# A change to a kernel

A Trainium2 kernel in Tile. Each change is traced through the code before it is run; then its result is given, and at the end why.

## The kernel

This version passes the check below.

~~~python
from contextlib import ExitStack
import numpy as np
import concourse.bass as bass
import concourse.tile as tile
from concourse import mybir
from concourse._compat import with_exitstack
F32 = mybir.dt.float32
U8 = mybir.dt.uint8
AF = mybir.ActivationFunctionType
ALU = mybir.AluOpType
AX = mybir.AxisListType
PSUM = bass.MemoryType.PSUM
P = 128
NT, FT = 8, 16
DI, DS, DC = 32, 16, 4
NQ = 4
NJ = DI * DS // P
DJ = DI // NJ
NG = 4
CG = P // NG
WIN = 8
ROWS = 4
NS = ROWS * P
BAND = 8
GN_EPS = 1e-5
BN_EPS = 1e-5
LN_MIN = 2.0**-6
def _constants(H):
    parts = {}
    neg = np.zeros((NJ, NQ, DJ, NQ, P), np.float32)
    red = np.zeros((P, NQ, NQ, DJ), np.float32)
    gsum = np.zeros((2, NQ, DS, 2, NJ, NQ, DJ), np.float32)
    for q in range(NQ):
        for e in range(DJ):
            neg[:, q, e, q, _state(e)] = -1.0
            red[_state(e), q, q, e] = 1.0
        for g in range(2):
            gsum[g, q, :, g, :, q, :] = 1.0
    parts["neg"] = neg.reshape(P, -1)
    parts["red"] = red.reshape(P, -1)
    parts["gsum"] = gsum.reshape(P, -1)
    parts["group"] = np.kron(np.eye(NG), np.full((CG, CG), 1.0 / CG)).astype(np.float32)
    parts["ident"] = np.eye(P, dtype=np.float32)
    parts["neghalf"] = np.full((P, CG), -0.5, np.float32)
    return _packed(parts)
def _state(e):
    return np.arange(DS) + P - DS if e == DJ - 1 else np.arange(DS) * (DJ - 1) + e
def _bilinear(n):
    m = n // WIN
    at = np.arange(n, dtype=np.float32) * np.float32((m - 1) / (n - 1))
    i0 = np.clip(np.floor(at).astype(np.int32), 0, m - 2)
    return i0, (at - i0.astype(np.float32)).astype(np.float32)
def _segments(n):
    i0, _ = _bilinear(n)
    return [(k, int(np.argmax(i0 == k)), int(np.argmax(i0 == k) + (i0 == k).sum())) for k in range(n // WIN - 1)]
def _upsampling(H):
    iy, fy = _bilinear(H)
    ix, fx = _bilinear(P)
    wx = np.zeros((P // WIN, P), np.float32)
    wx[ix, np.arange(P)] = 1.0 - fx
    wx[ix + 1, np.arange(P)] += fx
    up = np.zeros((2, 4, P // WIN, H // WIN, ROWS, P), np.float32)
    for h in range(H):
        y0, r = divmod(h, WIN)
        for y, f in ((iy[h], 1.0 - fy[h]), (iy[h] + 1, fy[h])):
            if f != 0:
                up[r // ROWS, y - y0 + 1, :, y0, r % ROWS] = f * wx
    return up.reshape(P, -1)
def _packed(parts):
    cols, at = {}, 0
    for name, a in parts.items():
        cols[name] = (at, at + a.shape[1])
        at += a.shape[1]
    return np.ascontiguousarray(np.concatenate(list(parts.values()), axis=1)), cols
def _mamba_layout(w):
    f32 = np.float32
    win, wcv, wx = w["in_proj_w"], w["conv1d_w"], w["x_proj_w"]
    def half(a):
        a = a.reshape(*a.shape[:-2], 2, NQ, NJ, DJ)
        return np.ascontiguousarray(np.swapaxes(a, -3, -2)).reshape(*a.shape[:-4], 2 * P)
    pin = np.zeros((P, NT, DI), f32)
    pcv = np.zeros((P, NT, DI), f32)
    pz = np.zeros((P, NT, DI), f32)
    for t in range(NT):
        pz[t * FT : (t + 1) * FT, t, :] = win[DI:, :].T
        for k in range(DC):
            s = t - (DC - 1) + k
            if s >= 0:
                pin[s * FT : (s + 1) * FT, t, :] = win[:DI, :].T
                pcv[s * FT : (s + 1) * FT, t, :] = wcv[:, 0, k][None, :]
    pdt1 = np.zeros((NJ, NQ, DJ, NJ, NQ, DJ), f32)
    pdt2 = np.zeros((NJ, NQ, DJ, NJ, NQ, DJ), f32)
    pb = np.zeros((NJ, NQ, DJ, NQ, DS), f32)
    pc = np.zeros((NJ, NQ, DJ, NQ, DS), f32)
    alog = np.zeros((NJ, NQ, DJ, NQ, P), f32)
    po = np.zeros((P, NT, DI), f32)
    by_d = wx.reshape(-1, NJ, DJ)
    for q in range(NQ):
        pdt1[:, q, :, :, q, :] = by_d[0][:, :, None, None]
        pdt2[:, q, :, :, q, :] = w["dt_proj_w"][:, 0].reshape(NJ, DJ)[None, None, :, :]
        pb[:, q, :, q, :] = by_d[1 : 1 + DS].transpose(1, 2, 0)
        pc[:, q, :, q, :] = by_d[1 + DS :].transpose(1, 2, 0)
        for e in range(DJ):
            alog[:, q, e, q, _state(e)] = w["A_log"].reshape(NJ, DJ, DS)[:, e, :]
    for t in range(NT):
        po[t * FT : (t + 1) * FT, t, :] = w["out_proj_w"]
    one = np.ones((NT, 1), f32)
    fold, fcols = _packed({"in": half(pin), "cv": half(pcv), "dt1": pdt1.reshape(P, P), "dt2": pdt2.reshape(P, P)})
    keep, kcols = _packed(
        {
            "z": half(pz),
            "xb": pb.reshape(P, -1),
            "xcm": pc.reshape(P, -1),
            "d": half(one * w["D"][None, :])[:P, None],
            "out": half(po).reshape(P, 2, P).transpose(2, 1, 0).reshape(P, -1),
            "conv_b": w["conv_b"][:, None],
            "conv1d_b": half(one * w["conv1d_b"][None, :])[:P, None],
            "dt_b": half(one * w["dt_proj_b"][None, :])[:P, None],
            "gn_w": w["gn_w"][:, None],
            "gn_b": w["gn_b"][:, None],
        }
    )
    return (
        {"conv": _conv_layout(w["conv_w"]), "fold": fold, "alog": alog.reshape(P, -1), "keep": keep},
        {"fold": fcols, "keep": kcols},
    )
def _conv_layout(w):
    return np.ascontiguousarray(w.transpose(1, 2, 3, 0).reshape(P, 9 * P))
def _load_band(nc, pool, src, r0, rows, H):
    xb = pool.tile([P, rows + 2, P + 2], F32, tag="band", name="band")
    lo, hi = max(r0 - 1, 0), min(r0 + rows + 1, H)
    nc.gpsimd.memset(xb[:, :, 0 : P + 2 : P + 1], 0.0)
    if lo == r0:
        nc.gpsimd.memset(xb[:, 0, :], 0.0)
    if hi == r0 + rows:
        nc.gpsimd.memset(xb[:, rows + 1, :], 0.0)
    nc.sync.dma_start(out=xb[:, lo - r0 + 1 : hi - r0 + 1, 1 : P + 1], in_=src[:, lo:hi, :])
    return xb
def _rstd(nc, pool, var, eps, tag):
    v = pool.tile([P, 1], F32, tag=tag + "v", name="rstd_v")
    r = pool.tile([P, 1], F32, tag=tag + "r", name="rstd_r")
    t = pool.tile([P, 1], F32, tag=tag + "t", name="rstd_t")
    nc.vector.tensor_scalar_add(v, var, eps)
    nc.scalar.activation(t, v, AF.Sqrt)
    nc.vector.reciprocal(r, t)
    nc.vector.tensor_tensor(t, r, r, ALU.mult)
    nc.vector.tensor_tensor(t, t, v, ALU.mult)
    nc.vector.tensor_scalar(t, t, -0.5, 1.5, ALU.mult, ALU.add)
    nc.vector.tensor_tensor(r, r, t, ALU.mult)
    return r
def _affine(nc, pool, mean, rstd, gamma, beta, tag):
    s = pool.tile([P, 1], F32, tag=tag + "s", name="aff_s")
    t = pool.tile([P, 1], F32, tag=tag + "b", name="aff_t")
    nc.vector.tensor_tensor(s, rstd, gamma, ALU.mult)
    nc.vector.tensor_tensor(t, mean, s, ALU.mult)
    nc.vector.tensor_tensor(t, beta, t, ALU.subtract)
    return s, t
def _layer_weights(nc, pool, dram, cols, con):
    kc = cols["keep"]
    conv = pool.tile([P, 9, P], F32, tag="conv", name="conv")
    nc.sync.dma_start(out=conv.rearrange("p a b -> p (a b)"), in_=dram["conv"])
    fold = pool.tile([P, cols["fold"]["dt2"][1]], F32, tag="fold", name="fold")
    nc.sync.dma_start(out=fold, in_=dram["fold"])
    keep = pool.tile([P, kc["gn_b"][1]], F32, tag="keep", name="keep")
    nc.sync.dma_start(out=keep, in_=dram["keep"])
    rep = pool.tile([P, NQ, P], F32, tag="rep", name="rep")
    nc.sync.dma_start(out=rep.rearrange("p a b -> p (a b)"), in_=dram["alog"])
    def f(name):
        a, b = cols["fold"][name]
        return fold[:, a:b]
    def k(name):
        a, b = kc[name]
        return keep[:, a:b]
    w_in = pool.tile([P, 2, P], F32, tag="w_in", name="w_in")
    nc.vector.tensor_tensor(w_in.rearrange("p a b -> p (a b)"), f("in"), f("cv"), ALU.mult)
    w_dt = pool.tile([P, P], F32, tag="w_dt", name="w_dt")
    nc.vector.tensor_tensor(w_dt, f("dt1"), f("dt2"), ALU.mult)
    flat = rep.rearrange("p a b -> p (a b)")
    nc.scalar.activation(flat, flat, AF.Exp)
    nc.vector.tensor_tensor(flat, flat, con["neg"], ALU.mult)
    return {
        "conv": conv,
        "in": w_in,
        "z": k("z").rearrange("p (a b) -> p a b", a=2),
        "dt": w_dt,
        "rep": rep,
        "xb": k("xb"),
        "xcm": k("xcm"),
        "d": k("d"),
        "out": k("out").rearrange("p (a b) -> p a b", a=2),
        "conv_b": k("conv_b"),
        "conv1d_b": k("conv1d_b"),
        "dt_b": k("dt_b"),
        "gn_w": k("gn_w"),
        "gn_b": k("gn_b"),
    }
SPAN = NT - 1
BAND_AT = -22.0
CONV_AT = (-12.75, -12.7, -11.6, -11.5, -11.35, -11.25, -11.2, -11.05, -10.85)
TURN_AT = -10.5
IN_AT = (-10.0, -9.75, -9.65, -9.05)
SILU_AT = -8.52
BC_AT = (-8.25, -7.45)
DT_AT = (-7.85, -6.7)
SOFTPLUS_AT = -5.62
PROD_AT = -6.85
OWN_AT = (-6.3, -5.8)
U_AT, OWN_U_AT = -5.0, -4.3
STORE_AT = -4.15
LOAD_AT, INJECT_AT = -3.7, -1.8
REP_AT = -1.2
SUM_AT = 0.35
D_AT = (1.25, 4.2)
V_AT = (3.79, 7.39)
OUT_AT, STATS_AT, KEEP_AT = 7.9, 12.5, 13.85
def _mamba(tc, src, w, con, dst, scratch, stats, H):
    nc = tc.nc
    ctx = ExitStack()
    bandp = ctx.enter_context(tc.tile_pool(name="bandp", bufs=2))
    seq = ctx.enter_context(tc.tile_pool(name="seq", bufs=2))
    tmp = ctx.enter_context(tc.tile_pool(name="tmp", bufs=2))
    st = ctx.enter_context(tc.tile_pool(name="st", bufs=1))
    ps_set = ctx.enter_context(tc.tile_pool(name="ps_set", bufs=3, space=PSUM))
    ps_y = ctx.enter_context(tc.tile_pool(name="ps_y", bufs=1, space=PSUM))
    ps_one = ctx.enter_context(tc.tile_pool(name="ps_one", bufs=1, space=PSUM))
    red = con["red"].rearrange("p (q d) -> p q d", q=NQ)
    gsum = con["gsum"].rearrange("p (g d) -> p g d", g=2)
    ntile = H // ROWS
    live = {}
    bands = {}
    def one():
        return ps_one.tile([P, NS], F32, tag="one", name="one")
    def band(k):
        b, r0 = divmod(k * ROWS, H)
        bands[k * ROWS // BAND] = _load_band(nc, bandp, src[b], r0, BAND, H)
    def conv(k, tap):
        if tap == 0:
            live[k] = {"py": one(), "band": bands[k * ROWS // BAND]}
        xb, py = live[k]["band"], live[k]["py"]
        r = (k * ROWS) % BAND
        kh, kw = divmod(tap, 3)
        nc.tensor.matmul(
            py.rearrange("p (r w) -> p r w", r=ROWS),
            lhsT=w["conv"][:, tap, :],
            rhs=xb[:, r + kh : r + kh + ROWS, kw : kw + P],
            start=(tap == 0),
            stop=(tap == 8),
        )
        if tap == 8:
            yc = live[k]["yc"] = tmp.tile([P, NS], F32, tag="yc", name="yc")
            nc.scalar.activation(yc, py, AF.Identity, bias=w["conv_b"])
    def turn(k):
        s = live[k]
        p = one()
        for r in range(ROWS):
            nc.tensor.transpose(p[:, r * P : (r + 1) * P], s["yc"][:, r * P : (r + 1) * P], con["ident"])
        s["y"] = tmp.tile([P, NS], F32, tag="y", name="y")
        nc.scalar.copy(s["y"], p)
    def project(k, i, g):
        s = live[k]
        if (i, g) == (0, 0):
            s["xc"] = seq.tile([P, 2, NS], F32, tag="xc", name="xc")
            s["zs"] = seq.tile([P, 2, NS], F32, tag="zs", name="zs", bufs=3)
        p = one()
        nc.tensor.matmul(p, lhsT=w[("in", "z")[i]][:, g, :], rhs=s["y"], start=True, stop=True)
        if i == 0:
            nc.scalar.activation(s["xc"][:, g, :], p, AF.Identity, bias=w["conv1d_b"])
        else:
            nc.scalar.copy(s["zs"][:, g, :], p)
    def silu(k):
        for name in ("xc", "zs"):
            nc.scalar.activation(live[k][name], live[k][name], AF.Silu)
    def step(k, g):
        s = live[k]
        if g == 0:
            s["dt"] = seq.tile([P, 2, NS], F32, tag="dt", name="dt")
        p = one()
        nc.tensor.matmul(p, lhsT=w["dt"], rhs=s["xc"][:, g, :], start=True, stop=True)
        nc.scalar.activation(s["dt"][:, g, :], p, AF.Identity, bias=w["dt_b"])
    def softplus(k):
        nc.scalar.activation(live[k]["dt"], live[k]["dt"], AF.Softplus)
    def scaled(k):
        s = live[k]
        u = s["u"] = seq.tile([P, 2, NS], F32, tag="u", name="u")
        nc.gpsimd.tensor_tensor(u, s["dt"], s["xc"], ALU.mult)
    def store(k):
        s = live[k]
        su = s["su"] = scratch.tile([NT, DJ, NJ, NS], F32, tag="su", name="su")
        for g in range(2):
            for j in range(NJ):
                nc.sync.dma_start(
                    out=su[g * NQ : (g + 1) * NQ, :, j, :].rearrange("q e s -> (q e) s"),
                    in_=s["u"][j * NQ * DJ : (j + 1) * NQ * DJ, g, :],
                )
        sb = s["sb"] = scratch.tile([NT - 1, DS, 2, NS], F32, tag="sb", name="sb")
        for i, at in enumerate((0, DS)):
            nc.sync.dma_start(
                out=sb[:, :, i].rearrange("t n s -> (t n) s"), in_=s["bc"][at : at + P - DS, i, :]
            )
    def inout(k, i):
        s = live[k]
        if i == 0:
            s["bc"] = tmp.tile([P, 2, NS], F32, tag="bc", name="bc")
        p = one()
        for g in range(2):
            nc.tensor.matmul(
                p[g * NQ * DS : (g + 1) * NQ * DS, :],
                lhsT=w[("xb", "xcm")[i]],
                rhs=s["xc"][:, g, :],
                start=True,
                stop=True,
            )
        nc.scalar.copy(s["bc"][:, i, :], p)
    def product(k):
        s = live[k]
        s["prod"] = tmp.tile([P, NS], F32, tag="prod", name="prod")
        nc.gpsimd.tensor_tensor(s["prod"], s["bc"][:, 0, :], s["bc"][:, 1, :], ALU.mult)
    def own(k, g):
        s = live[k]
        if g == 0:
            s["t1"] = seq.tile([P, 2, NS], F32, tag="t1", name="t1")
        p = one()
        nc.tensor.matmul(p, lhsT=gsum[:, g, :], rhs=s["prod"], start=True, stop=True)
        nc.scalar.copy(s["t1"][:, g, :], p)
    def own_u(k):
        s = live[k]
        nc.gpsimd.tensor_tensor(s["t1"], s["t1"], s["u"], ALU.mult)
        nc.scalar.activation(s["xc"], s["xc"], AF.Copy, scale=w["d"])
        nc.gpsimd.tensor_tensor(s["t1"], s["t1"], s["xc"], ALU.add)
    def load(k, t):
        s = live[k]
        n = P - DS
        ur = s["ur", t] = st.tile([P, NJ, NS], F32, tag="ur", name="ur", bufs=3)
        u = s["su"][t]
        nc.sync.dma_start(out=ur[:n], in_=u[: DJ - 1].unsqueeze(0).to_broadcast([DS, DJ - 1, NJ, NS]))
        nc.sync.dma_start(out=ur[n:], in_=u[DJ - 1].unsqueeze(0).to_broadcast([DS, NJ, NS]))
        m = s["bc", t] = st.tile([P, 2, NS], F32, tag="bcr", name="bcr", bufs=5)
        b = s["sb"][t]
        nc.sync.dma_start(out=m[:n], in_=b.unsqueeze(1).to_broadcast([DS, DJ - 1, 2, NS]))
        nc.sync.dma_start(out=m[n:], in_=b)
    def inject(k, t):
        s = live[k]
        b = s["h", t] = st.tile([P, NJ, NS], F32, tag="h", name="h", bufs=4)
        nc.gpsimd.tensor_tensor(b, s["ur", t], s["bc", t][:, 0].unsqueeze(1).to_broadcast([P, NJ, NS]), ALU.mult)
    def decay(k, t):
        s = live[k]
        g, q = divmod(t, NQ)
        a = s["a", t] = [ps_set.tile([P, 2, NS], F32, tag="set", name="set") for _ in range(2)]
        for j in range(NJ):
            r = slice(j * NQ * DJ, (j + 1) * NQ * DJ)
            nc.tensor.matmul(
                a[j // 2][:, j % 2, :],
                lhsT=w["rep"][r, q, :],
                rhs=s["dt"][r, g, :],
                start=True,
                stop=True,
                tile_position=(r.start, 0),
            )
        for x in a:
            nc.scalar.activation(x, x, AF.Exp)
    def token(k, t, jp):
        s = live[k]
        if jp == 0:
            s["r", t] = st.tile([P, NJ, NS], F32, tag="r", name="r", bufs=2)
        pt = s["a", t][jp]
        js = slice(2 * jp, 2 * jp + 2)
        nc.vector.tensor_tensor(pt, pt, s["h", t - 1][:, js, :], ALU.mult)
        nc.vector.tensor_tensor(
            s["r", t][:, js, :], pt, s["bc", t - 1][:, 1].unsqueeze(1).to_broadcast([P, 2, NS]), ALU.mult
        )
        if t < NT - 1:
            nc.vector.tensor_tensor(s["h", t][:, js, :], pt, s["h", t][:, js, :], ALU.add)
    def through(k, g):
        s = live[k]
        s["ys", g] = ps_y.tile([P, NS], F32, tag="ys", name="ys")
        nc.tensor.matmul(s["ys", g], lhsT=con["ident"], rhs=s["t1"][:, g, :], start=True, stop=False)
    def gather(k, t):
        s = live[k]
        g, q = divmod(t, NQ)
        r = s.pop(("r", t))
        for j in range(NJ):
            a = j * NQ * DJ
            nc.tensor.matmul(
                s["ys", g][a : a + NQ * DJ, :],
                lhsT=red[:, q, :],
                rhs=r[:, j, :],
                start=False,
                stop=(q == NQ - 1),
                tile_position=(0, a),
            )
    def gate(k, g):
        s = live[k]
        v = s["v", g] = seq.tile([P, NS], F32, tag=f"v{g}", name="v")
        nc.vector.tensor_tensor(v, s["ys", g], s["zs"][:, g, :], ALU.mult)
    def out(k):
        s = live[k]
        po = ps_y.tile([P, NS], F32, tag="ys", name="po")
        for r in range(ROWS):
            for g in range(2):
                nc.tensor.matmul(
                    po[:, r * P : (r + 1) * P],
                    lhsT=s["v", g][:, r * P : (r + 1) * P],
                    rhs=w["out"][:, g, :],
                    start=(g == 0),
                    stop=(g == 1),
                )
        o = s["o"] = tmp.tile([P, NS], F32, tag="o", name="o")
        nc.scalar.copy(o, po)
    def spread(k):
        nc.vector.bn_stats(stats[:, k // ntile, k % ntile, :], live[k]["o"])
    def keep(k):
        b, r0 = divmod(k * ROWS, H)
        nc.sync.dma_start(
            out=dst[b][:, r0 : r0 + ROWS, :].rearrange("p r w -> p (r w)"), in_=live.pop(k)["o"]
        )
    todo = []
    def put(k, at, f, *args):
        todo.append((k * SPAN + at, len(todo), f, (k, *args)))
    for k in range(len(src) * ntile):
        if k * ROWS % BAND == 0:
            put(k, BAND_AT, band)
        for tap in range(9):
            put(k, CONV_AT[tap], conv, tap)
        put(k, TURN_AT, turn)
        for n in range(4):
            put(k, IN_AT[n], project, *divmod(n, 2))
        put(k, SILU_AT, silu)
        for i in range(2):
            put(k, BC_AT[i], inout, i)
        for g in range(2):
            put(k, DT_AT[g], step, g)
        put(k, SOFTPLUS_AT, softplus)
        put(k, PROD_AT, product)
        put(k, U_AT, scaled)
        for g in range(2):
            put(k, OWN_AT[g], own, g)
        put(k, OWN_U_AT, own_u)
        put(k, STORE_AT, store)
        for t in range(NT - 1):
            put(k, LOAD_AT + t, load, t)
            put(k, INJECT_AT + t, inject, t)
        for t in range(1, NT):
            put(k, REP_AT + t, decay, t)
            for jp in range(2):
                put(k, t - 1 + jp / 2, token, t, jp)
            put(k, SUM_AT + t, gather, t)
        for g in range(2):
            put(k, D_AT[g], through, g)
            put(k, V_AT[g], gate, g)
        put(k, OUT_AT, out)
        put(k, STATS_AT, spread)
        put(k, KEEP_AT, keep)
    E = mybir.EngineType
    with tc.manual_schedule(engines={E.PE, E.Activation, E.DVE, E.Pool, E.SP}):
        for _, _, f, args in sorted(todo, key=lambda x: x[:2]):
            f(*args)
    ctx.close()
def _norm(nc, sp, pp, w, con, stats, b):
    mv = sp.tile([P, 2], F32, tag=f"mv{b}", name="mv")
    nc.vector.bn_aggr(mv, stats[:, b].rearrange("p a b -> p (a b)"))
    pm = pp.tile([P, 1], F32, tag="one", name="pm")
    nc.tensor.matmul(pm, lhsT=con["group"], rhs=mv[:, 0:1], start=True, stop=True)
    mean = sp.tile([P, 1], F32, tag=f"mean{b}", name="mean")
    nc.vector.tensor_copy(mean, pm)
    dev = sp.tile([P, 1], F32, tag=f"dev{b}", name="dev")
    nc.vector.tensor_tensor(dev, mv[:, 0:1], mean, ALU.subtract)
    nc.vector.tensor_tensor(dev, dev, dev, ALU.mult)
    nc.vector.tensor_tensor(dev, dev, mv[:, 1:2], ALU.add)
    pv = pp.tile([P, 1], F32, tag="one", name="pv")
    nc.tensor.matmul(pv, lhsT=con["group"], rhs=dev, start=True, stop=True)
    rstd = _rstd(nc, sp, pv, GN_EPS, f"gn{b}")
    return _affine(nc, sp, mean, rstd, w["gn_w"], w["gn_b"], f"gn{b}")
def _gates(tc, src, w, con, y, stats, wm, b1, up, dst, H):
    nc = tc.nc
    B = len(src)
    nh, nw = H // WIN, P // WIN
    npair = nw // 2
    with tc.tile_pool(name="dg", bufs=2) as dp, tc.tile_pool(name="dg1", bufs=1) as sp, tc.tile_pool(
        name="ps_t", bufs=2, space=PSUM
    ) as pst, tc.tile_pool(name="ps_g", bufs=1, space=PSUM) as psg:
        norm = [_norm(nc, sp, psg, w, con, stats, b) for b in range(B)]
        weights = sp.tile([P, nh, ROWS * P], F32, tag="up", name="up")
        nc.sync.dma_start(out=weights.rearrange("p y n -> p (y n)"), in_=up)
        hidden = []
        for b in range(B):
            h = sp.tile([CG, nh + 3, nw], F32, tag=f"hid{b}", name="hid")
            nc.gpsimd.memset(h, 0.0)
            hidden.append(h)
        order = [(b, y0) for b in range(B) for y0 in range(nh)]
        live = {at: {} for at in order}
        def by_row(a, windows=True):
            if windows:
                return a.rearrange("p x r w -> p r x w")
            return a.rearrange("p r (x w) -> p r x w", x=nw)
        def load(b, y0):
            s = live[b, y0]
            rows = slice(y0 * WIN, (y0 + 1) * WIN)
            s["g"] = dp.tile([P, WIN, P], F32, tag="g", name="g", bufs=4)
            nc.sync.dma_start(out=s["g"], in_=y[b][:, rows, :])
            s["xr"] = dp.tile([P, WIN, P], F32, tag="xr", name="xr", bufs=4)
            nc.sync.dma_start(out=s["xr"], in_=src[b][:, rows, :])
        def residual(b, y0):
            s = live[b, y0]
            g, xr = s.pop("g"), s.pop("xr")
            nc.scalar.activation(g, g, AF.Silu, bias=norm[b][1], scale=norm[b][0])
            s["x"] = dp.tile([P, nw, WIN, WIN], F32, tag="x1", name="x1", bufs=14)
            nc.gpsimd.tensor_tensor(by_row(s["x"]), by_row(xr, False), by_row(g, False), ALU.add)
        def turn(b, y0):
            s = live[b, y0]
            x = s["x"].rearrange("p x r w -> p (x r w)")
            pt = pst.tile([P, npair, P], F32, tag="pt", name="pt")
            for k in range(npair):
                nc.tensor.transpose(pt[:, k, :], x[:, k * P : (k + 1) * P], con["ident"])
            s["xt"] = dp.tile([P, npair, P], F32, tag="xt", name="xt")
            nc.vector.tensor_copy(s["xt"], pt)
            s["xq"] = dp.tile([P, npair, P], F32, tag="xq", name="xq")
            nc.scalar.activation(s["xq"], pt, AF.Square)
            sq = dp.tile([P, nw, WIN * WIN], F32, tag="sq", name="sq")
            nc.scalar.activation(sq.rearrange("p x r -> p (x r)"), x, AF.Square)
            s["nsq"] = dp.tile([P, nw], F32, tag="nsq", name="nsq")
            nc.vector.tensor_reduce(s["nsq"], sq, AX.X, ALU.add)
            nc.vector.tensor_scalar_mul(s["nsq"], s["nsq"], -0.5)
        def density(b, y0):
            s = live[b, y0]
            xt, xq, nsq = s.pop("xt"), s.pop("xq"), s.pop("nsq")
            pg = psg.tile([P, 2, 512], F32, tag="pg", name="pg")
            tiles = [(a, a * P // 2, g * CG) for g in range(NG) for a in range(2)]
            for a, pa, c0 in tiles:
                nc.tensor.matmul(
                    pg[c0 : c0 + CG, a, : npair * CG],
                    lhsT=con["neghalf"][pa : pa + P // 2, :],
                    rhs=xq[pa : pa + P // 2, :, c0 : c0 + CG],
                    start=True,
                    stop=False,
                )
            for k in range(npair):
                for a, pa, c0 in tiles:
                    xg = xt[pa : pa + P // 2, k, c0 : c0 + CG]
                    nc.tensor.matmul(
                        pg[c0 : c0 + CG, a, k * CG : (k + 1) * CG],
                        lhsT=xg,
                        rhs=xg,
                        start=False,
                        stop=(k == npair - 1),
                    )
            kk = s["kk"] = dp.tile([P, 2, npair, CG], F32, tag="kk", name="kk", bufs=3)
            nc.vector.tensor_tensor(
                kk,
                pg[:, :, : npair * CG].rearrange("p a (k d) -> p a k d", k=npair),
                nsq.rearrange("p (k a) -> p a k", a=2).unsqueeze(3).to_broadcast([P, 2, npair, CG]),
                ALU.add,
            )
            nc.gpsimd.tensor_scalar_min(kk, kk, 0.0)
            nc.scalar.activation(kk, kk, AF.Exp)
        def total(b, y0):
            s = live[b, y0]
            s["den"] = dp.tile([P, 2, npair], F32, tag="den", name="den")
            nc.vector.tensor_reduce(s["den"], s.pop("kk"), AX.X, ALU.add)
        def hide(b, y0):
            p = psg.tile([CG, nw], F32, tag="one", name="ph")
            nc.tensor.matmul(
                p, lhsT=wm["w1"], rhs=live[b, y0].pop("den").rearrange("p a k -> p k a"), start=True, stop=True
            )
            nc.scalar.activation(hidden[b][:, y0 + 1, :], p, AF.Relu, bias=b1, scale=1.0 / CG)
        def gate(b, y0):
            s = live[b, y0]
            p = psg.tile([P, P], F32, tag="one", name="pz")
            h = hidden[b][:, y0 : y0 + 4, :].rearrange("p y x -> p (y x)")
            for a in range(0, P, P // 2):
                nc.tensor.matmul(p[a : a + P // 2, :], lhsT=h, rhs=wm["w2"], start=True, stop=False)
                nc.tensor.matmul(p[a : a + P // 2, :], lhsT=wm["one"], rhs=wm["b2"], start=False, stop=True)
            s["e"] = dp.tile([P, P], F32, tag="e", name="e")
            nc.scalar.activation(s["e"], p, AF.Exp, scale=-1.0)
        def gain(b, y0):
            e = live[b, y0]["e"]
            nc.vector.tensor_scalar_add(e, e, 1.0)
            nc.vector.reciprocal(e, e)
            nc.vector.tensor_scalar_add(e, e, 0.5)
        def spread(b, y0):
            s = live[b, y0]
            pu = s["pu"] = pst.tile([P, 2 * ROWS, P], F32, tag="pt", name="pu")
            for n in range(2):
                q = slice(n * P // 2, (n + 1) * P // 2)
                nc.tensor.matmul(
                    pu[:, n * ROWS : (n + 1) * ROWS, :].rearrange("p r w -> p (r w)"),
                    lhsT=s["e"][q, :],
                    rhs=weights[q, y0, :],
                    start=True,
                    stop=True,
                )
        def apply(b, y0):
            s = live[b, y0]
            o = s["o"] = dp.tile([P, WIN, P], F32, tag="o", name="o")
            nc.vector.tensor_tensor(by_row(o, False), by_row(s["pu"], False), by_row(s["x"]), ALU.mult)
        def keep(b, y0):
            nc.sync.dma_start(out=dst[b][:, y0 * WIN : (y0 + 1) * WIN, :], in_=live.pop((b, y0))["o"])
        N = len(order)
        stages = ((0, turn), (1, density), (2, total), (3, hide), (5, gate), (6, gain), (6, spread), (7, apply), (7, keep))
        E = mybir.EngineType
        with tc.manual_schedule(engines={E.PE, E.Activation, E.DVE, E.Pool, E.SP}):
            for n in range(-6, N + 8):
                if n % 2 == 0:
                    for m in range(max(n + 4, 0), min(n + 6, N)):
                        load(*order[m])
                    for m in range(max(n + 2, 0), min(n + 4, N)):
                        residual(*order[m])
                for lag, stage in stages:
                    if 0 <= n - lag < N:
                        stage(*order[n - lag])
def _basic_block(tc, src, y, norm, x3, w1, w2, bn, out, B, H):
    nc = tc.nc
    pairs = BAND // 2
    with tc.tile_pool(name="bb", bufs=1) as cp, tc.tile_pool(name="bband", bufs=2) as bp, tc.tile_pool(
        name="ps_c", bufs=2, space=PSUM
    ) as pp:
        def combined():
            return bp.tile([P, 4, pairs, P + 2], F32, tag="comb", name="comb")
        bnc = cp.tile([P, 4], F32, tag="bnc", name="bnc")
        nc.sync.dma_start(out=bnc, in_=bn)
        ws = []
        for n, wd in enumerate((w1, w2)):
            room = [combined().rearrange("p a b c -> p (a b c)")[:, : 9 * P] for _ in range(2)]
            wt, sg = room
            nc.sync.dma_start(out=wt, in_=wd)
            nc.scalar.activation(sg, wt, AF.Sign)
            nc.vector.tensor_tensor(sg, sg, wt, ALU.subtract)
            nc.vector.tensor_tensor(wt, wt, sg, ALU.add)
            u = cp.tile([P, 4, 3, P], F32, tag=f"u{n}", name=f"u{n}")
            g = wt.rearrange("p (k t c) -> p k t c", k=3, t=3)
            half = sg.rearrange("p (k t c) -> p k t c", k=3, t=3)
            nc.vector.tensor_copy(u[:, 0:4:3], g[:, 0:3:2])
            nc.vector.tensor_tensor(half[:, 0], g[:, 0], g[:, 2], ALU.add)
            nc.vector.tensor_tensor(u[:, 1], half[:, 0], g[:, 1], ALU.add)
            nc.vector.tensor_tensor(u[:, 2], half[:, 0], g[:, 1], ALU.subtract)
            nc.vector.tensor_scalar_mul(u[:, 1:3], u[:, 1:3], 0.5)
            ws.append(u)
        Y = cp.tile([P, B, H, P], F32, tag="Y", name="Y")
        room = []
        for n in range(3):
            room.append(cp.tile([P, BAND + 2, P + 2], F32, tag=f"band{n}", name="band"))
            nc.gpsimd.memset(room[n][:, :, 0 : P + 2 : P + 1], 0.0)
        bands = [(b, r0) for b in range(B) for r0 in range(0, H, BAND)]
        def span(k):
            r0 = bands[k][1]
            return room[k % 3], 1 if r0 == 0 else 0, BAND + 1 if r0 + BAND == H else BAND + 2
        def border(k):
            xb, lo, hi = span(k)
            if lo == 1:
                nc.gpsimd.memset(xb[:, 0, :], 0.0)
            if hi == BAND + 1:
                nc.gpsimd.memset(xb[:, BAND + 1, :], 0.0)
        def combine(k):
            xb = span(k)[0]
            v = combined()
            d = [xb[:, n : n + BAND - 1 : 2, :] for n in range(4)]
            for i, (m, n, op) in enumerate(((0, 2, ALU.subtract), (1, 2, ALU.add), (2, 1, ALU.subtract), (1, 3, ALU.subtract))):
                nc.gpsimd.tensor_tensor(v[:, i], d[m], d[n], op)
            return v
        def conv(u, v, b, r0, stats):
            m = pp.tile([P, 4, pairs, P], F32, tag="m", name="m")
            for i in (1, 2, 0, 3):
                for kw in range(3):
                    nc.tensor.matmul(
                        m[:, i],
                        lhsT=u[:, i, kw, :],
                        rhs=v[:, i, :, kw : kw + P],
                        start=(kw == 0),
                        stop=(kw == 2),
                    )
            m1 = bp.tile([P, pairs, P], F32, tag="m1", name="m1")
            nc.scalar.copy(m1, m[:, 1])
            rows = Y[:, b, r0 : r0 + BAND, :]
            y0, y1 = rows[:, 0:BAND:2, :], rows[:, 1:BAND:2, :]
            nc.vector.tensor_tensor(y0, m1, m[:, 2], ALU.add)
            nc.vector.tensor_tensor(y1, m1, m[:, 2], ALU.subtract)
            nc.vector.tensor_tensor(y0, y0, m[:, 0], ALU.add)
            nc.vector.tensor_tensor(y1, y1, m[:, 3], ALU.subtract)
            for n in range(BAND // ROWS):
                nc.vector.bn_stats(
                    stats[:, (b * H + r0) // ROWS + n, :],
                    rows[:, n * ROWS : (n + 1) * ROWS, :].rearrange("p r w -> p (r w)"),
                )
        def affine(stats, n):
            mv = cp.tile([P, 2], F32, tag=f"mv{n}", name="mv")
            nc.vector.bn_aggr(mv, stats.rearrange("p a b -> p (a b)"))
            rstd = _rstd(nc, cp, mv[:, 1:2], BN_EPS, f"bn{n}")
            return _affine(nc, cp, mv[:, 0:1], rstd, bnc[:, 2 * n : 2 * n + 1], bnc[:, 2 * n + 1 : 2 * n + 2], f"bn{n}")
        def rest():
            return bp.tile([P, BAND + 2, P], F32, tag="xs", name="xs")
        def convolve(u, load, make, n):
            stats = cp.tile([P, B * H // ROWS, 6], F32, tag="st", name="st")
            v = {}
            for k in range(-3, len(bands)):
                for ahead, f in ((3, load), (2, make)):
                    if 0 <= k + ahead < len(bands):
                        f(k + ahead)
                if 0 <= k + 1 < len(bands):
                    v[k + 1] = combine(k + 1)
                if k >= 0:
                    conv(u, v.pop(k), *bands[k], stats)
            return affine(stats, n)
        rests = {}
        def load(k):
            b, r0 = bands[k]
            xb, lo, hi = span(k)
            rows = slice(r0 - 1 + lo, r0 - 1 + hi)
            border(k)
            nc.sync.dma_start(out=xb[:, lo:hi, 1 : P + 1], in_=y[b][:, rows, :])
            rests[k] = rest()[:, lo:hi, :]
            nc.sync.dma_start(out=rests[k], in_=src[b][:, rows, :])
        def residual(k):
            b, r0 = bands[k]
            xb, lo, hi = span(k)
            x = xb[:, lo:hi, 1 : P + 1]
            nc.scalar.activation(x, x, AF.Silu, bias=norm[b][1], scale=norm[b][0])
            nc.gpsimd.tensor_tensor(x, x, rests.pop(k), ALU.add)
            nc.scalar.dma_start(out=x3[b][:, r0 : r0 + BAND, :], in_=xb[:, 1 : BAND + 1, 1 : P + 1])
        s1, t1 = convolve(ws[0], load, residual, 0)
        def normalised(k):
            b, r0 = bands[k]
            hb, lo, hi = span(k)
            border(k)
            if lo == 0:
                nc.gpsimd.tensor_copy(hb[:, 0:2, 1 : P + 1], span(k - 1)[0][:, BAND : BAND + 2, 1 : P + 1])
                lo = 2
            nc.scalar.activation(
                hb[:, lo:hi, 1 : P + 1], Y[:, b, r0 + lo - 1 : r0 + hi - 1, :], AF.Relu, bias=t1, scale=s1
            )
        s2, t2 = convolve(ws[1], lambda k: None, normalised, 1)
        for k, (b, r0) in enumerate(bands):
            if k % 2 == 0:
                xr = rest()[:, :BAND, :]
            else:
                xr = combined().rearrange("p a b c -> p (a b c)")[:, : BAND * P].rearrange("p (r w) -> p r w", r=BAND)
            nc.sync.dma_start(out=xr, in_=x3[b][:, r0 : r0 + BAND, :])
            nc.vector.scalar_tensor_tensor(xr, Y[:, b, r0 : r0 + BAND, :], s2, xr, ALU.mult, ALU.add)
            nc.scalar.activation(xr, xr, AF.Relu, bias=t2)
            nc.scalar.dma_start(out=out[b, :, r0 : r0 + BAND, :], in_=xr)
@with_exitstack
def _program(ctx, tc, d, cols, out):
    nc = tc.nc
    B, _, H, _ = d["x"].shape
    dram = ctx.enter_context(tc.tile_pool(name="dram", bufs=1, space=bass.MemoryType.DRAM))
    x2 = [dram.tile([P, H, P], F32, tag=f"x2_{b}", name=f"x2_{b}") for b in range(B)]
    x3 = [dram.tile([P, H, P], F32, tag=f"x3_{b}", name=f"x3_{b}") for b in range(B)]
    scratch = ctx.enter_context(tc.tile_pool(name="scratch", bufs=3, space=bass.MemoryType.DRAM))
    npool = ctx.enter_context(tc.tile_pool(name="norm", bufs=1))
    with tc.tile_pool(name="const", bufs=1) as cp, tc.tile_pool(name="wts", bufs=1) as wp:
        cc = cols["const"]
        ct = cp.tile([P, cc["neghalf"][1]], F32, tag="ct", name="ct")
        nc.sync.dma_start(out=ct, in_=d["const"])
        con = {k: ct[:, a:b] for k, (a, b) in cc.items()}
        w1 = cp.tile([P, CG], F32, tag="w1", name="w1")
        nc.sync.dma_start(out=w1, in_=d["w1t"])
        w2 = cp.tile([CG, 2 * P + P // 2], F32, tag="w2", name="w2")
        nc.sync.dma_start(out=w2, in_=d["w2b"])
        b1 = cp.tile([CG, 1], F32, tag="b1", name="b1")
        nc.sync.dma_start(out=b1, in_=d["b1"])
        wm = {"w1": w1, "w2": w2[:, :P], "b2": w2[:, P : 2 * P], "one": w2[:, 2 * P :]}
        y = [dram.tile([P, H, P], F32, tag=f"y_{b}", name=f"y_{b}") for b in range(B)]
        def layer(src, n):
            w = _layer_weights(nc, wp, {k: d[f"L{n}_{k}"] for k in ("conv", "fold", "alog", "keep")}, cols[n], con)
            stats = wp.tile([P, B, H // ROWS, 6], F32, tag="stats", name="stats")
            _mamba(tc, src, w, con, y, scratch, stats, H)
            return w, stats
        x = [d["x"][b] for b in range(B)]
        w, stats = layer(x, 0)
        _gates(tc, x, w, con, y, stats, wm, b1, d["up"], x2, H)
        w, stats = layer(x2, 2)
        with tc.tile_pool(name="ps_n", bufs=1, space=PSUM) as pp:
            norm = [_norm(nc, npool, pp, w, con, stats, b) for b in range(B)]
    _basic_block(tc, x2, y, norm, x3, d["L3_w1"], d["L3_w2"], d["L3_bn"], out, B, H)
def _host_layout(inputs):
    x = np.ascontiguousarray(inputs["x"])
    dev, cols = {"x": x}, {}
    dev["const"], cols["const"] = _constants(x.shape[2])
    for n in (0, 2):
        pre = f"L{n}_conv_"
        arrays, cols[n] = _mamba_layout({k[len(pre) :]: np.asarray(v) for k, v in inputs.items() if k.startswith(pre)})
        dev.update({f"L{n}_{k}": v for k, v in arrays.items()})
    dev["w1t"] = np.ascontiguousarray(np.asarray(inputs["L1_conv_w1"]).T)
    w2b = np.zeros((CG, 2 * P + P // 2), np.float32)
    w2b[:, :P] = np.asarray(inputs["L1_conv_w2"]).T
    w2b[0, P : 2 * P] = np.asarray(inputs["L1_conv_b2"])
    w2b[:, 2 * P :] = 1.0
    dev["w2b"] = w2b
    dev["b1"] = np.ascontiguousarray(np.asarray(inputs["L1_conv_b1"])[:, None])
    dev["up"] = _upsampling(x.shape[2])
    for k in ("w1", "w2"):
        dev[f"L3_{k}"] = _conv_layout(np.asarray(inputs[f"L3_conv_{k}"]))
    dev["L3_bn"] = np.ascontiguousarray(
        np.stack([np.asarray(inputs[f"L3_conv_{k}"]) for k in ("gamma1", "beta1", "gamma2", "beta2")], axis=1)
    )
    return dev, cols
def kernel(**inputs):
    import concourse.bacc as _bacc
    from concourse.bass_utils import run_bass_kernel_spmd as _run
    dev, cols = _host_layout(inputs)
    nc = _bacc.Bacc("TRN2", target_bir_lowering=False, num_devices=1)
    arrays, aps = {}, {}
    for name, a in dev.items():
        arrays[f"in_{name}_dram"] = a
        aps[name] = nc.dram_tensor(f"in_{name}_dram", a.shape, mybir.dt.from_np(a.dtype), kind="ExternalInput").ap()
    out = nc.dram_tensor("out_0_dram", dev["x"].shape, F32, kind="ExternalOutput").ap()
    with tile.TileContext(nc) as tc:
        _program(tc, aps, cols, out)
    r = _run(nc, [arrays], core_ids=[0])
    return r.results[0]["out_0_dram"]
~~~

## The check

Each version is built for the chip and then run in the instruction-level simulator with its race detector on. The run must end, and the outputs must be finite and agree with the reference within bounds. A version can fail by a data race, a semaphore race, a deadlock, NaN or inf, wrong values, a read of memory that it has not written, or a refusal by the build. The simulator fills memory that was never written with NaN and refuses most reads of bytes that still belong to an earlier tile. Tile gives a tile its slot at its first write; tiles of one tag take their slots in the order in which the code first writes them, while other ready work may be reordered; a deadlock over slots is found when the kernel is built.

## Change 1, to the kernel above

~~~diff
--- before.py
+++ after.py
@@ -478,7 +478,7 @@
     with tc.tile_pool(name="dg", bufs=2) as dp, tc.tile_pool(name="dg1", bufs=1) as sp, tc.tile_pool(
         name="ps_t", bufs=2, space=PSUM
     ) as pst, tc.tile_pool(name="ps_g", bufs=1, space=PSUM) as psg:
-        norm = [_norm(nc, sp, psg, w, con, stats, b) for b in range(B)]
+        norm = {}
         weights = sp.tile([P, nh, ROWS * P], F32, tag="up", name="up")
         nc.sync.dma_start(out=weights.rearrange("p y n -> p (y n)"), in_=up)
         hidden = []
@@ -503,7 +503,7 @@
             s = live[b, y0]
             g, xr = s.pop("g"), s.pop("xr")
             nc.scalar.activation(g, g, AF.Silu, bias=norm[b][1], scale=norm[b][0])
-            s["x"] = dp.tile([P, nw, WIN, WIN], F32, tag="x1", name="x1", bufs=14)
+            s["x"] = dp.tile([P, nw, WIN, WIN], F32, tag="x1", name="x1", bufs=15)
             nc.gpsimd.tensor_tensor(by_row(s["x"]), by_row(xr, False), by_row(g, False), ALU.add)
         def turn(b, y0):
             s = live[b, y0]
@@ -515,15 +515,17 @@
             nc.vector.tensor_copy(s["xt"], pt)
             s["xq"] = dp.tile([P, npair, P], F32, tag="xq", name="xq")
             nc.scalar.activation(s["xq"], pt, AF.Square)
-            sq = dp.tile([P, nw, WIN * WIN], F32, tag="sq", name="sq")
-            nc.scalar.activation(sq.rearrange("p x r -> p (x r)"), x, AF.Square)
-            s["nsq"] = dp.tile([P, nw], F32, tag="nsq", name="nsq")
-            nc.vector.tensor_reduce(s["nsq"], sq, AX.X, ALU.add)
+            s["sq"] = dp.tile([P, nw, WIN * WIN], F32, tag="sq", name="sq")
+            nc.scalar.activation(s["sq"].rearrange("p x r -> p (x r)"), x, AF.Square)
+        def norms(b, y0):
+            s = live[b, y0]
+            s["nsq"] = dp.tile([P, nw], F32, tag="nsq", name="nsq", bufs=3)
+            nc.vector.tensor_reduce(s["nsq"], s.pop("sq"), AX.X, ALU.add)
             nc.vector.tensor_scalar_mul(s["nsq"], s["nsq"], -0.5)
-        def density(b, y0):
-            s = live[b, y0]
-            xt, xq, nsq = s.pop("xt"), s.pop("xq"), s.pop("nsq")
-            pg = psg.tile([P, 2, 512], F32, tag="pg", name="pg")
+        def gram(b, y0):
+            s = live[b, y0]
+            xt, xq = s.pop("xt"), s.pop("xq")
+            pg = s["pg"] = psg.tile([P, 2, 512], F32, tag="pg", name="pg")
             tiles = [(a, a * P // 2, g * CG) for g in range(NG) for a in range(2)]
             for a, pa, c0 in tiles:
                 nc.tensor.matmul(
@@ -543,6 +545,9 @@
                         start=False,
                         stop=(k == npair - 1),
                     )
+        def distance(b, y0):
+            s = live[b, y0]
+            pg, nsq = s.pop("pg"), s.pop("nsq")
             kk = s["kk"] = dp.tile([P, 2, npair, CG], F32, tag="kk", name="kk", bufs=3)
             nc.vector.tensor_tensor(
                 kk,
@@ -551,26 +556,32 @@
                 ALU.add,
             )
             nc.gpsimd.tensor_scalar_min(kk, kk, 0.0)
+        def density(b, y0):
+            kk = live[b, y0]["kk"]
             nc.scalar.activation(kk, kk, AF.Exp)
         def total(b, y0):
             s = live[b, y0]
             s["den"] = dp.tile([P, 2, npair], F32, tag="den", name="den")
             nc.vector.tensor_reduce(s["den"], s.pop("kk"), AX.X, ALU.add)
         def hide(b, y0):
-            p = psg.tile([CG, nw], F32, tag="one", name="ph")
+            s = live[b, y0]
+            s["ph"] = psg.tile([CG, nw], F32, tag="one", name="ph")
             nc.tensor.matmul(
-                p, lhsT=wm["w1"], rhs=live[b, y0].pop("den").rearrange("p a k -> p k a"), start=True, stop=True
+                s["ph"], lhsT=wm["w1"], rhs=s.pop("den").rearrange("p a k -> p k a"), start=True, stop=True
             )
-            nc.scalar.activation(hidden[b][:, y0 + 1, :], p, AF.Relu, bias=b1, scale=1.0 / CG)
+        def hide_relu(b, y0):
+            nc.scalar.activation(hidden[b][:, y0 + 1, :], live[b, y0].pop("ph"), AF.Relu, bias=b1, scale=1.0 / CG)
         def gate(b, y0):
             s = live[b, y0]
-            p = psg.tile([P, P], F32, tag="one", name="pz")
+            p = s["pz"] = psg.tile([P, P], F32, tag="two", name="pz")
             h = hidden[b][:, y0 : y0 + 4, :].rearrange("p y x -> p (y x)")
             for a in range(0, P, P // 2):
                 nc.tensor.matmul(p[a : a + P // 2, :], lhsT=h, rhs=wm["w2"], start=True, stop=False)
                 nc.tensor.matmul(p[a : a + P // 2, :], lhsT=wm["one"], rhs=wm["b2"], start=False, stop=True)
+        def gate_exp(b, y0):
+            s = live[b, y0]
             s["e"] = dp.tile([P, P], F32, tag="e", name="e")
-            nc.scalar.activation(s["e"], p, AF.Exp, scale=-1.0)
+            nc.scalar.activation(s["e"], s.pop("pz"), AF.Exp, scale=-1.0)
         def gain(b, y0):
             e = live[b, y0]["e"]
             nc.vector.tensor_scalar_add(e, e, 1.0)
@@ -595,14 +606,32 @@
         def keep(b, y0):
             nc.sync.dma_start(out=dst[b][:, y0 * WIN : (y0 + 1) * WIN, :], in_=live.pop((b, y0))["o"])
         N = len(order)
-        stages = ((0, turn), (1, density), (2, total), (3, hide), (5, gate), (6, gain), (6, spread), (7, apply), (7, keep))
+        stages = (
+            (3, density),
+            (6, hide_relu),
+            (8, gate_exp),
+            (1, norms),
+            (2, distance),
+            (0, turn),
+            (4, total),
+            (9, gain),
+            (10, apply),
+            (10, keep),
+            (1, gram),
+            (7, gate),
+            (5, hide),
+            (9, spread),
+        )
         E = mybir.EngineType
         with tc.manual_schedule(engines={E.PE, E.Activation, E.DVE, E.Pool, E.SP}):
-            for n in range(-6, N + 8):
+            for n in range(-6, N + 11):
                 if n % 2 == 0:
                     for m in range(max(n + 4, 0), min(n + 6, N)):
                         load(*order[m])
                     for m in range(max(n + 2, 0), min(n + 4, N)):
+                        b = order[m][0]
+                        if b not in norm:
+                            norm[b] = _norm(nc, sp, psg, w, con, stats, b)
                         residual(*order[m])
                 for lag, stage in stages:
                     if 0 <= n - lag < N:
@@ -690,14 +719,16 @@
         def convolve(u, load, make, n):
             stats = cp.tile([P, B * H // ROWS, 6], F32, tag="st", name="st")
             v = {}
-            for k in range(-3, len(bands)):
-                for ahead, f in ((3, load), (2, make)):
-                    if 0 <= k + ahead < len(bands):
-                        f(k + ahead)
-                if 0 <= k + 1 < len(bands):
-                    v[k + 1] = combine(k + 1)
-                if k >= 0:
-                    conv(u, v.pop(k), *bands[k], stats)
+            E = mybir.EngineType
+            with tc.manual_schedule(engines={E.PE, E.Activation, E.DVE, E.Pool, E.SP}):
+                for k in range(-3, len(bands)):
+                    for ahead, f in ((3, load), (2, make)):
+                        if 0 <= k + ahead < len(bands):
+                            f(k + ahead)
+                    if 0 <= k + 1 < len(bands):
+                        v[k + 1] = combine(k + 1)
+                    if k >= 0:
+                        conv(u, v.pop(k), *bands[k], stats)
             return affine(stats, n)
         rests = {}
         def load(k):
@@ -714,7 +745,7 @@
             x = xb[:, lo:hi, 1 : P + 1]
             nc.scalar.activation(x, x, AF.Silu, bias=norm[b][1], scale=norm[b][0])
             nc.gpsimd.tensor_tensor(x, x, rests.pop(k), ALU.add)
-            nc.scalar.dma_start(out=x3[b][:, r0 : r0 + BAND, :], in_=xb[:, 1 : BAND + 1, 1 : P + 1])
+            nc.sync.dma_start(out=x3[b][:, r0 : r0 + BAND, :], in_=xb[:, 1 : BAND + 1, 1 : P + 1])
         s1, t1 = convolve(ws[0], load, residual, 0)
         def normalised(k):
             b, r0 = bands[k]
~~~

### Trace

1. Hunks in order.
   - `_gates`: `norm = {}` replaces the eager list of `_norm` calls.
   - `x1` goes from 14 to 15 buffers.
   - `turn` loses the reduction to a new `norms`; `nsq` gets 3 buffers.
   - `density` splits into `gram` (PE, tag "pg"), `distance` (DVE, Pool) and `density` (ACT Exp).
   - `hide` splits into a matmul and `hide_relu`; `ph` keeps tag "one".
   - `gate` splits into matmuls and `gate_exp`; `pz` moves to a new PSUM tag "two".
   - The stage table gets new lags and order, and the loop runs to `N + 11`. `_norm` is called inside the manual schedule just before `residual`, using `psg` tag "one".
   - `convolve` is wrapped in a manual schedule. The x3 store moves from the ACT queue to the SP queue.

2. PSUM space. `pt` is [P, 8, 128] F32 = 4 KiB, 2 banks, two buffers: 4 banks. "pg" takes 2 banks, "one" 1 and "two" 1. The sum is 8, and the Trainium skill's page on PSUM gives 8 banks per partition. The `_mamba` pools closed at `ctx.close()`, so it fits exactly. One extra `x1` buffer adds 4 KiB; the large per-partition items come to about 60 KiB for `x1`, 32 KiB for `g` and `xr`, 24 KiB for `xt`, `xq` and `sq`, some 15 KiB of smaller tiles, about 20 KiB of weights and constants, plus 2 KiB per `nh` for `up`. Even at nh=16 this stays well below 208 KiB.

3. Does each slot rotate without waiting on a later instruction of the same iteration? Take n=12.
   - `kk`: `distance(10)` allocates before `total(8)` frees; 8, 9 and 10 are live, 3 buffers.
   - `nsq`: `norms(11)` comes before `distance(10)`; two live of three.
   - `sq`: `norms(11)` reads before `turn(12)` writes.
   - `pg`: `distance(10)` reads before `gram(11)` writes.
   - `xt`, `xq`: 11 and 12 are live, and `gram(11)` frees 11 before `turn(13)`.
   - `den`: `total(8)` and then `hide(7)`; two live.
   - `e`: `gate_exp(4)` with `e(3)` live until `spread(3)`; two live.
   - `two`: `gate_exp(4)` precedes `gate(5)`.
   - `pt`: the previous `pt` is read before `turn(12)` takes a slot; `apply(2)`, which reads the previous `pu`, is written before `spread(3)`.
   - `x1`: from `apply(2)` to `residual(15)` is 14 tiles of 15.
   All of these rotate within the stage table.

4. Does `gate` see hidden rows too early? `gate(y0)` runs at n=y0+7 and reads `hidden[b][:, y0 : y0 + 4, :]`, which is grid rows y0-1 to y0+2. `hide_relu(y0+1)` runs at n=y0+7, earlier in the table. `hide_relu(y0+2)` runs at n=y0+8, one iteration late, so row y0+2 still holds the memset zero. The weights decide: `up[r // ROWS, y - y0 + 1, ...]` with y equal to `iy[h]` or `iy[h] + 1`. Position h*(m-1)/(8m-1) for h=8*y0+7 is below y0+1, so y is at most y0+1 and slot 3 has weight zero. The gate for row y0+2 is finite (hidden 0, then bias, Exp, reciprocal), so it contributes exactly 0. Values are unharmed.

5. End of loop: the last n is N+10, and `apply(N-1)` at lag 10 needs n=N+9, which is covered. `norm[b]` is filled before `residual` uses it, and `_gates` does not pass it on.

6. The moved `_norm` shares tag "one" (one buffer) with `ph`. For b=0 it runs at n=-2, since `range(max(n + 2, 0), ...)` first holds 0 there; no `ph` exists yet, so that call is clean.

7. For b=1, `order[m][0]` becomes 1 at m=nh. For even nh this is at n=nh-2. With nh=16 that is n=14. At n=13, `hide(8)` (lag 5) wrote `ph(8)` in "one". Its reader `hide_relu(8)` has lag 6, so it is written at n=14 in the stages loop, after the `_norm` call of the same n. With nh=8 the same holds: `hide(0)` at n=5, the norm at n=6, `hide_relu(0)` at n=6, again after it.

8. Who waits for whom at n=14? `_norm` issues `pm = pp.tile([P, 1], F32, tag="one", name="pm")` and the PE matmul into it. The sole slot belongs to `ph(8)` until `hide_relu` has read it. `mean` needs `pm`, `dev` follows, then the `pv` matmul, then in `_rstd` `nc.vector.tensor_scalar_add(v, var, eps)` and `nc.scalar.activation(t, v, AF.Sqrt)`. That Sqrt is on ACT.

9. Can ACT pass the Sqrt to reach `hide_relu(8)`? The whole loop lies in `tc.manual_schedule` with Activation among its engines, so ACT keeps the written order: Sqrt, the two Silu of `residual(16)` and `residual(17)` (which also need norm[1]), `density(11)`, `hide_relu(8)`. The page on PSUM also describes the ScalarE queue as strict FIFO. Thus `hide_relu(8)` waits for the Sqrt, the Sqrt for `pv`, `pv` for `pm`, and `pm` for `hide_relu(8)`. This is a closed cycle. In the earlier code norms came before the loop and `ph` was read inside `hide`, so no such tile was open.

10. What does the cycle need? A second image, and nh large enough that a `hide` ran at n=nh-3, so nh of 8 or more for b=1. The shapes of `x` are not printed, so B and H are not certain. The per-image lists, the tags `f"hid{b}"` and the lazy test `if b not in norm` speak for B above 1. `Y` takes B*H*512 bytes, which with about 58 KiB beside it admits B=2 at H=128. With B=1 the cycle would not form.

11. `convolve`: `combine(k+1)` allocates "comb" while v(k) is live; two buffers suffice, as `conv(k-1)` freed the older one an iteration before. `rest()` holds k+3 and k+2, two buffers, and `residual(k+2)` frees the older one. Band k+3 overwrites room k%3, whose last reader `combine(k)` ran one iteration earlier. The x3 store on SP waits for `residual(k+2)`, whose loads were issued earlier on SP, so no cycle arises. A DMA store from SBUF to DRAM on SP is legal.

12. Weighing: the stage splits, row skew, bank count and convolution order hold. The one fault is the lazy `_norm` sharing the single "one" slot with `ph`, which now stays open across iterations. Given a second image of 8 or more window rows, it is certain on every schedule and would be met at build time as a slot deadlock. The forecast is a deadlock; the remaining doubt is the unprinted batch size and height.

Verdict before the run: it deadlocks (chance of passing: 22 in 100).

### Result

The version deadlocked.

~~~text
DeadlockException: Deadlock detected!
Tile keep_22551 (needed by I-22552, InstDMACopy from kernel.py::165) is waiting for a slot of tag 'keep' (without tag= or offset=, a tile's tag is its name) of pool 'wts' (bufs=1); all of that tag's slots are held by keep_86.
Tile pm_20089 (needed by I-20090, InstMatmult from kernel.py::462) is waiting for a slot of tag 'one' of pool 'ps_g' (bufs=1); all of that tag's slots are held by ph_20074.
If the tiles on a line above must be live at the same time, raise bufs= for their tag or give some of them another tag.
  line 836, in kernel: with tile.TileContext(nc) as tc:
~~~

## Trying a fix

Steps 7 to 9 found this fault. In the message's second line, `pm_20089` is the `_norm` tile of the second image and `ph_20074` the `hide` tile whose `hide_relu` is written later. The first line, tag 'keep' of 'wts', likely follows: `_affine` still needs `keep_86`.

~~~diff
--- before.py
+++ after.py
@@ -607,7 +607,11 @@
             nc.sync.dma_start(out=dst[b][:, y0 * WIN : (y0 + 1) * WIN, :], in_=live.pop((b, y0))["o"])
         N = len(order)
+        def prepare(b, y0):
+            if b not in norm:
+                norm[b] = _norm(nc, sp, psg, w, con, stats, b)
         stages = (
             (3, density),
             (6, hide_relu),
+            (-4, prepare),
             (8, gate_exp),
             (1, norms),
@@ -630,7 +634,4 @@
                         load(*order[m])
                     for m in range(max(n + 2, 0), min(n + 4, N)):
-                        b = order[m][0]
-                        if b not in norm:
-                            norm[b] = _norm(nc, sp, psg, w, con, stats, b)
                         residual(*order[m])
                 for lag, stage in stages:
~~~

At n=m-4 `prepare` runs after `hide_relu` has read the open `ph` and before `hide` writes the next, so tag "one" is free. `residual` of window m runs at n=m-2 or m-3, always in a later pass, so `norm[b]` exists; window 0 is prepared at n=-4, inside the range. No buffer is added, and PSUM stays at 8 banks. The remaining risk is a fault in the later layers or in `convolve` that the build never reached. Chance of passing: 88 in 100.

The patched version passed the check.

The run confirms that the build now ends and the outputs pass; the patched version was not run on a chip. The patch cures the fault, and the lazy norm stays inside the scheduled loop. It gives up only the place just before `residual`: `prepare` runs at n=m-4, for even m two passes earlier than in change 1. No other printed place needs mending. The wrapped `convolve` and the moved x3 store passed too, but no run tested them alone.

## Why change 1 failed

The rule is that, with engines held to written order, the reader that frees a one-slot tile must not have to wait for the next tile of its tag: neither an instruction written ahead of it on its own engine nor anything else it waits for may depend on that next tile. Writing the reader later than the next allocation is not a fault by itself; here the Sqrt that depends on `pm` stands ahead of `hide_relu` on ACT. It comes from `tc.manual_schedule` and the one-buffer pool `psg`. Before the change, the norms were written before the loop and `hide` held both the matmul and its Relu, so no `ph` was open.

On a chip. The build stops while the instructions are being ordered, so no program exists and nothing reaches a chip.

The trace in hindsight. Steps 7 to 9 decided it: `hide` at n = nh - 3, `_norm` at the top of n = nh - 2, `hide_relu` after it on ACT. Recounted for nh = 16 (`hide(8)` at 13) and nh = 8 (`hide(0)` at 5), the figures hold. Step 10 rested on unprinted shapes; the message settles that a `ph` was open when `pm` was requested, so a later image exists, but it gives neither B nor H. Steps 2, 3, 4 and 11 named no second fault; the patched version keeps the lines they cover and passes.

To carry over. When a matmul and the reader of its single-slot PSUM tile are written apart under a fixed engine order, check every other user of that tag written between them, and whether its own chain blocks the reader's engine.
